# Moving a third of the one-hot source rows in the edge-count loop from the vector engine to the scalar engine

A Trainium2 kernel in raw Bass, reviewed for correctness before it was run.

## The reference

~~~python
import numpy as np
import jax
import jax.numpy as jnp
def _softmax(x, axis=-1):
    return jax.nn.softmax(x, axis=axis)
def _gelu(x):
    return jax.nn.gelu(x, approximate=True)
def _silu(x):
    return jax.nn.silu(x)
def _sigmoid(x):
    return jax.nn.sigmoid(x)
def _layernorm(x, axis=-1, eps=1e-05):
    m = jnp.mean(x, axis=axis, keepdims=True)
    v = jnp.var(x, axis=axis, keepdims=True)
    return (x - m) / jnp.sqrt(v + eps)
def _scatter_add(tgt, idx, src, axis=0):
    return tgt.at[idx].add(src)
def _segment_sum(src, seg, n):
    return jax.ops.segment_sum(src, seg, n)
kernel_name = 'mk_gnn_resnorm_d2_gnn_r32_b1bfe8'
def setup_inputs(seed: int=0):
    np.random.seed(seed)
    _w = jnp.asarray
    def _rec_inputs():
        import jax
        import jax.numpy as jnp
        _gk = jax.random.key(seed)
        x = -0.0004402 + 1 * jax.random.normal(jax.random.fold_in(_gk, 1), (3125, 16), jnp.float32)
        src = jax.random.randint(jax.random.fold_in(_gk, 2), (100000,), 0, 3125, jnp.int32)
        dst = jnp.minimum((3125 * jax.random.uniform(jax.random.fold_in(_gk, 3), (100000,)) ** 2.0).astype(jnp.int32), 99999)
        _o = jnp.argsort(dst, stable=True)
        src = src[_o]
        dst = dst[_o]
        edge_attr_16 = -3.57403e-05 + 0.999761 * jax.random.normal(jax.random.fold_in(_gk, 12), (100000, 16), jnp.float32)
        return (x, src, dst, edge_attr_16)
    x, src, dst, edge_attr_16 = _rec_inputs()
    def _L0_gnn_setup():
        import jax, jax.numpy as jnp
        import numpy as np
        N_NODES = 30000
        N_EDGES = 9375
        IN_FEATS = 16
        OUT_FEATS = 16
        EDGE_DIM = 16
        key = jax.random.key(seed)
        ks = jax.random.split(key, 8)
        feat = jax.random.normal(ks[0], (N_NODES, IN_FEATS), dtype=jnp.float32)
        efeat = jax.random.normal(ks[1], (N_EDGES, EDGE_DIM), dtype=jnp.float32)
        W_msg = jax.random.normal(ks[2], (EDGE_DIM, IN_FEATS * OUT_FEATS), dtype=jnp.float32) * 0.1
        b_msg = jnp.zeros((IN_FEATS * OUT_FEATS,), dtype=jnp.float32)
        W_attn = jax.random.normal(ks[3], (EDGE_DIM, IN_FEATS * OUT_FEATS), dtype=jnp.float32) * 0.1
        b_attn = jnp.zeros((IN_FEATS * OUT_FEATS,), dtype=jnp.float32)
        src = jax.random.randint(ks[4], (N_EDGES,), 0, N_NODES, dtype=jnp.int32)
        dst = jax.random.randint(ks[5], (N_EDGES,), 0, N_NODES, dtype=jnp.int32)
        return {'feat': feat, 'efeat': efeat, 'W_msg': W_msg, 'b_msg': b_msg, 'W_attn': W_attn, 'b_attn': b_attn, 'src': src, 'dst': dst}
    _L0_gnn_all = _L0_gnn_setup()
    _L0_gnn_in = {k: v for k, v in _L0_gnn_all.items() if k in ('W_msg', 'b_msg', 'W_attn', 'b_attn')}
    del _L0_gnn_all
    def _L1_gnn_setup():
        import jax, jax.numpy as jnp
        import numpy as np
        N_NODES = 6250
        N_EDGES = 100000
        F_IN = 16
        N_CLASSES = 16
        def _gin_conv(x, src, dst, eps, wa, ba, wb, bb, n_nodes):
            agg = jax.ops.segment_sum(x[src], dst, num_segments=n_nodes)
            h = (1.0 + eps) * x + agg
            h = jax.nn.relu(h @ wa + ba) @ wb + bb
            return h
        key = jax.random.key(seed)
        ks = jax.random.split(key, 8)
        s = 1.0 / np.sqrt(F_IN)
        return {'x': jax.random.normal(ks[0], (N_NODES, F_IN), dtype=jnp.float32), 'edge_index': jax.random.randint(ks[1], (2, N_EDGES), 0, N_NODES, dtype=jnp.int32), 'eps1': jnp.zeros((), dtype=jnp.float32), 'w1a': jax.random.normal(ks[2], (F_IN, 16), dtype=jnp.float32) * s, 'b1a': jnp.zeros((16,), dtype=jnp.float32), 'w1b': jax.random.normal(ks[3], (16, 16), dtype=jnp.float32) * 0.25, 'b1b': jnp.zeros((16,), dtype=jnp.float32), 'eps2': jnp.zeros((), dtype=jnp.float32), 'w2a': jax.random.normal(ks[4], (16, N_CLASSES), dtype=jnp.float32) * 0.25, 'b2a': jnp.zeros((N_CLASSES,), dtype=jnp.float32), 'w2b': jax.random.normal(ks[5], (N_CLASSES, N_CLASSES), dtype=jnp.float32) * 0.25, 'b2b': jnp.zeros((N_CLASSES,), dtype=jnp.float32)}
    _L1_gnn_all = _L1_gnn_setup()
    _L1_gnn_in = {k: v for k, v in _L1_gnn_all.items() if k in ('eps1', 'w1a', 'b1a', 'w1b', 'b1b', 'eps2', 'w2a', 'b2a', 'w2b', 'b2b')}
    del _L1_gnn_all
    return {'x': x, 'src': src, 'dst': dst, 'edge_attr_16': edge_attr_16, 'L0_gnn_W_msg': _L0_gnn_in['W_msg'], 'L0_gnn_b_msg': _L0_gnn_in['b_msg'], 'L0_gnn_W_attn': _L0_gnn_in['W_attn'], 'L0_gnn_b_attn': _L0_gnn_in['b_attn'], 'L1_gnn_eps1': _L1_gnn_in['eps1'], 'L1_gnn_w1a': _L1_gnn_in['w1a'], 'L1_gnn_b1a': _L1_gnn_in['b1a'], 'L1_gnn_w1b': _L1_gnn_in['w1b'], 'L1_gnn_b1b': _L1_gnn_in['b1b'], 'L1_gnn_eps2': _L1_gnn_in['eps2'], 'L1_gnn_w2a': _L1_gnn_in['w2a'], 'L1_gnn_b2a': _L1_gnn_in['b2a'], 'L1_gnn_w2b': _L1_gnn_in['w2b'], 'L1_gnn_b2b': _L1_gnn_in['b2b']}
def reference(x, src, dst, edge_attr_16, L0_gnn_W_msg, L0_gnn_b_msg, L0_gnn_W_attn, L0_gnn_b_attn, L1_gnn_eps1, L1_gnn_w1a, L1_gnn_b1a, L1_gnn_w1b, L1_gnn_b1b, L1_gnn_eps2, L1_gnn_w2a, L1_gnn_b2a, L1_gnn_w2b, L1_gnn_b2b):
    import jax
    import jax.numpy as jnp
    def _L0_gnn_ref(feat, efeat, W_msg, b_msg, W_attn, b_attn, src, dst):
        import jax, jax.numpy as jnp
        import numpy as np
        N_NODES = 30000
        N_EDGES = 9375
        IN_FEATS = 16
        OUT_FEATS = 16
        EDGE_DIM = 16
        N, in_f = feat.shape
        E = efeat.shape[0]
        w_m = (efeat @ W_msg + b_msg).reshape(E, in_f, -1)
        w_a = (efeat @ W_attn + b_attn).reshape(E, in_f, -1)
        h_src = feat[src][:, :, None]
        e1 = w_m * h_src
        e2 = w_a * h_src
        seg_max = jax.ops.segment_max(e2, dst, num_segments=N)
        ex = jnp.exp(e2 - seg_max[dst])
        denom = jax.ops.segment_sum(ex, dst, num_segments=N)
        attn = ex / denom[dst]
        ft = jax.ops.segment_sum(e1 * attn, dst, num_segments=N)
        return ft.sum(axis=1)
    def _L1_gnn_ref(x, edge_index, eps1, w1a, b1a, w1b, b1b, eps2, w2a, b2a, w2b, b2b):
        import jax, jax.numpy as jnp
        import numpy as np
        N_NODES = 6250
        N_EDGES = 100000
        F_IN = 16
        N_CLASSES = 16
        def _gin_conv(x, src, dst, eps, wa, ba, wb, bb, n_nodes):
            agg = jax.ops.segment_sum(x[src], dst, num_segments=n_nodes)
            h = (1.0 + eps) * x + agg
            h = jax.nn.relu(h @ wa + ba) @ wb + bb
            return h
        src, dst = (edge_index[0], edge_index[1])
        n = x.shape[0]
        h = jax.nn.relu(_gin_conv(x, src, dst, eps1, w1a, b1a, w1b, b1b, n))
        h = _gin_conv(h, src, dst, eps2, w2a, b2a, w2b, b2b, n)
        return jax.nn.log_softmax(h, axis=1)
    edge_index = jnp.stack([src, dst])
    x = _layernorm(x + _L0_gnn_ref(x, edge_attr_16, L0_gnn_W_msg, L0_gnn_b_msg, L0_gnn_W_attn, L0_gnn_b_attn, src, dst), axis=-1)
    x = _layernorm(x + _L1_gnn_ref(x, edge_index, L1_gnn_eps1, L1_gnn_w1a, L1_gnn_b1a, L1_gnn_w1b, L1_gnn_b1b, L1_gnn_eps2, L1_gnn_w2a, L1_gnn_b2a, L1_gnn_w2b, L1_gnn_b2b), axis=-1)
    return x
_drawn_inputs = setup_inputs
def setup_inputs(seed=0):
    import zlib
    import numpy as np
    out = dict(_drawn_inputs(seed))
    spreads = {'L0_gnn_b_msg': (0.0, 0.1),
     'L0_gnn_b_attn': (0.0, 0.1),
     'L1_gnn_b1a': (0.0, 0.8),
     'L1_gnn_b1b': (0.0, 0.549),
     'L1_gnn_b2a': (0.0, 2.0),
     'L1_gnn_b2b': (0.0, 2.0)}
    factors = {}
    for name, (base, spread) in spreads.items():
        noise = np.random.default_rng([zlib.crc32(name.encode()), seed]).standard_normal(out[name].shape)
        drawn = base * np.exp(spread * noise) if base else spread * noise
        out[name] = jnp.asarray(drawn.astype(out[name].dtype))
    for name, factor in factors.items():
        out[name] = (out[name] * factor).astype(out[name].dtype)
    return out
~~~

## The kernel before

This version passed the check below.

Parts that the change does not touch are left out, as marked.

~~~python
from contextlib import ExitStack
import concourse.bass as bass
from concourse import mybir
F32 = mybir.dt.float32
BF16 = mybir.dt.bfloat16
FP16 = mybir.dt.float16
I32 = mybir.dt.int32
ALU = mybir.AluOpType
ACT = mybir.ActivationFunctionType
AX = mybir.AxisListType
P = 128
N = 3125
E = 100000
F = 16
C = F * F
NT = -(-N // P)
NP = NT * P
G = 8
PAIRS = G // 2
GROUPS = (E + N * (G - 1)) // G
T = -(-GROUPS // (3 * P)) * 3
S = T * P
ROW = 102
KROWS = 100
SR = 256
SROWS = -(-E // SR)
STEPS = -(-(T + NT) // 4) * 4
WIN = 20
NW = NP // WIN
WG = 16
CW = WIN * NT
EU = 3
UNITS = -(-E // (EU * P))
RT = E // (EU * P) + NW
RC = -(-RT // P)
LOOPS = ((E // G) // (3 * P) + 1, T // 3)
JOINS = ((E // G // P + NT + 3) // 4, STEPS // 4)
CH = 3 * P
BIG = 1.0e30
FAR = 3.0e38
FLAG = N
PREP = 8
PP = 125
PC = E // PP // PREP
EPS = 1e-5
EXACT = 256
BLOCKS = [(n0, min(512, NP - n0)) for n0 in range(0, NP, 512)]
NB = len(BLOCKS)
# ... lines 49 to 52 left out
def program(nc, x, src, dst, ef, w_msg, b_msg, w_att, b_att, gin, out):
    with ExitStack() as ctx:
        def sem(name):
            return ctx.enter_context(nc.semaphore(name))
        def sb(name, shape, dt, at=ctx):
            return at.enter_context(nc.sbuf_tensor(name, shape, dt))
        def dram(name, shape, dt):
            return nc.dram_tensor(name, shape, dt).ap()
# ... lines 61 to 73 left out
        quad = ctx.enter_context(nc.psum_tensor("quad", [P, 4, 512], F32))
        bank = [quad[:, i, :] for i in range(4)] + [ctx.enter_context(nc.psum_tensor(f"bank{i}", [P, 512], F32)) for i in range(4, 8)]
# ... lines 76 to 182 left out
        levelx = ExitStack()
        x_sb = sb("x_sb", [P, NT, F], F32, levelx)
        sum0 = sb("sum0", [P, NT, F], F32, levelx)
        square0 = sb("square0", [P, NT, F], F32, levelx)
        levelx.close()
        ginx = ExitStack()
        cnt = sb("cnt", [P, NT, NP], BF16, ginx)
        zero_b = sb("zero_b", [P, CW], BF16, ginx)
        gw = sb("gw", [3 * F, 2, F], F32, ginx)
        gwe = sb("gwe", [F, 2, F], F32, ginx)
        gb = sb("gb", [F + 1, 2, F], F32, ginx)
        gba = sb("gba", [F, 2], F32, ginx)
        geps = sb("geps", [F, 2], F32, ginx)
        left = sb("left", [P, CW], BF16, ginx)
        full = sb("full", [P, CW], F32, ginx)
        left_any = sb("left_any", [P, CW], BF16, ginx)
        left_p = sb("left_p", [P, 1], F32, ginx)
        left_1 = sb("left_1", [1, 1], F32, ginx)
        flag = sb("flag", [1, 1], I32, ginx)
        wins = ExitStack()
        hot_lo = sb("hot_lo", [P, EU, P], BF16, wins)
        hot_key = sb("hot_key", [P, EU, CW], BF16, wins)
        key_s = sb("key_s", [P, EU, RT], F32, wins)
        lo_s = sb("lo_s", [P, EU, RT], F32, wins)
        wins.close()
        convs = ExitStack()
        xs = sb("xs", [P, NT, 3, F], BF16, convs)
        xr = sb("xr", [P, NT, F], F32, convs)
        xt = sb("xt", [F, 2, 512], F32, convs)
        agg = sb("agg", [3 * F, 2, 512], F32, convs)
        ut = sb("ut", [F + 1, 2, 512], F32, convs)
        left_sums = sb("left_sums", [3 * F, WIN], F32, convs)
        extra = sb("extra", [3 * F, 512], F32, convs)
        hn = sb("hn", [P, NT, F], F32, convs)
        hn2 = sb("hn2", [P, NT, F], F32, convs)
        convs.close()
        ginx.close()
        (
            const_ready, pool_step, dve_step, in_x, in_last, in_src, pad_out, last_ready, last_bcast,
            rows_found, search_in, start_ready, start_turned, start_kept, start_out, row_in, row_ready,
            row_out, nm_in, nm_turned, scatter_ready, scattered, table_in, carry_ready, carry_turned,
            carry_scanned, carry_back, owner_ready, owner_out, owner_in, fence_ready, fence_out,
            owners_turned, tables_ready, w_in, w_split, w_out, wk_ready, wk_bcast, er_in, er_ready, er_turned,
            fill_ready, rows_high, rows_resid, rows_mid, rows_done, x_out, pre_fill, flag_done, rows_turned,
            eft_done, slot_product, slot_scored, max_taken, shifted, exp_done, weighed, sum_done, max_turned,
            max_kept, sums_kept, fence_in, scan_done, back_done, scans_ready, mc_done, node_max_turned,
            sub_done, wexp_done, wmul_done, own_done, node_ps, node_add, ln_var, ln_sd, x1_ready, hot_ready,
            hot_used, win_ps, win_ev, gin_in, xs_ready, conv_ps, conv_ev, xt_ps, xt_ev, hid_ps, hid_ev, map2,
            lsm_e, lsm_s, lsm_l, y_ready, out_done, zero_ready, x_zero, iters_bcast, units_ready, src_out, left_made, acc_zero,
            tile_hot_ready, step_owners, left_ready, left_or, left_out, left_past, any_ready, any_turned,
            flag_ready, zeros_out, left_in, left_ps, left_kept, sums_out, extra_in, agg_ready
        ) = [sem(n) for n in (
            "const_ready pool_step dve_step in_x in_last in_src pad_out last_ready last_bcast rows_found "
            "search_in start_ready start_turned start_kept start_out row_in row_ready row_out nm_in nm_turned "
            "scatter_ready scattered table_in carry_ready carry_turned carry_scanned carry_back owner_ready "
            "owner_out owner_in fence_ready fence_out owners_turned tables_ready w_in w_split w_out wk_ready "
            "wk_bcast er_in er_ready er_turned fill_ready rows_high rows_resid rows_mid rows_done x_out pre_fill "
            "flag_done rows_turned eft_done slot_product slot_scored max_taken shifted exp_done weighed sum_done "
            "max_turned max_kept sums_kept fence_in scan_done back_done scans_ready mc_done node_max_turned "
            "sub_done wexp_done wmul_done own_done node_ps node_add ln_var ln_sd x1_ready hot_ready hot_used "
            "win_ps win_ev gin_in xs_ready conv_ps conv_ev xt_ps xt_ev hid_ps hid_ev map2 lsm_e lsm_s lsm_l "
            "y_ready out_done zero_ready x_zero iters_bcast units_ready src_out left_made acc_zero tile_hot_ready step_owners left_ready "
            "left_or left_out left_past any_ready any_turned flag_ready zeros_out left_in left_ps left_kept "
            "sums_out extra_in agg_ready").split()]
        ef_ld = [sem(f"ef_ld{i}") for i in range(2)]
        rows_out = [sem(f"rows_out{i}") for i in range(2)]
        blk_in = [sem(f"blk_in{i}") for i in range(3)]
        h_in = [sem(f"h_in{i}") for i in range(3)]
        spill_out = [sem(f"spill_out{i}") for i in range(3)]
        md_in = [sem(f"md_in{i}") for i in range(4)]
        def scores(b, j, n):
            return em[:, b, j:j + n, :, 0, :].rearrange("p j i o -> p (j i) o")
        def messages(b, j, n):
            return em[:, b, j:j + n, :, 1, :].rearrange("p j i o -> p (j i) o")
        def loops(eng):
            return eng.value_load(counts[0:1, 0:1], min_val=LOOPS[0] - 3, max_val=LOOPS[1] - 3) + 3
        def joins(eng):
            return eng.value_load(counts[0:1, 1:2], min_val=JOINS[0] - 3, max_val=JOINS[1] - 3) + 3
        def dense_windows(eng):
            return eng.value_load(counts[0:1, 2:3], min_val=0, max_val=NW - 1) + 1
        def window_iters(engine, v):
            return nc.values_load_multi_w_load_instructions(win_iter[0:1, bass.ds(WG * v, WG + 1)], [engine], min_val=0,
                                                            max_val=RT)[1]
        block = ctx.enter_context(nc.Block())
        @block.sync
        def _(sp):
# ... lines 269 to 276 left out
            sp.dma_start(dst_rows[SROWS:SROWS + 1, :], pads_i[0:1, :]).then_inc(pad_out, 16)
            sp.dma_start(src_rows[0:SROWS - 1, :], src[0:(SROWS - 1) * SR].rearrange("(r c) -> r c", c=SR)).then_inc(src_out, 16)
            sp.dma_start(src_rows[SROWS - 1:SROWS, 0:last], src[(SROWS - 1) * SR:E].rearrange("(a c) -> a c", a=1)).then_inc(src_out, 16)
            sp.dma_start(src_rows[SROWS - 1:SROWS, last:SR], pads_i[0:1, 0:SR - last]).then_inc(src_out, 16)
            sp.dma_start(src_rows[SROWS:SROWS + 1, :], pads_i[0:1, :]).then_inc(src_out, 16)
            sp.dma_start(x_table[0:N, :], x).then_inc(x_out, 16)
            sp.dma_start(x_table[FLAG:FLAG + N, :].rearrange("(p r) f -> p (r f)", p=PP), ones_t[:, :]).then_inc(x_out, 16)
# ... lines 284 to 310 left out
            def spill(t, b):
                sp.wait_ge(sums_kept, t + 1)
                sp.dma_start(group_sums[bass.ds(t, 1)].rearrange("a p c -> p (a c)"), spb[:, b, :]).then_inc(spill_out[b], 16)
            for t in range(3):
                spill(t, t)
# ... lines 316 to 324 left out
            def load(k, b):
                ge(sp, node_ps, k - 3)
                sp.nop(nofuse=True)
                tile = sp.value_load(step_tile[0:1, bass.ds(k, 1)], min_val=0, max_val=T - 1)
                sp.dma_start(md[:, b, :], group_sums[bass.ds(tile, 1)].rearrange("a p c -> p (a c)")).then_inc(md_in[b], 16)
            for k in range(4):
                load(k, k)
            with sp.Fori(1, joins(sp)) as i:
                for b in range(4):
                    load(4 * i + b, b)
            sp.wait_ge(x_zero, 1)
            sp.dma_start(x_sb[:, 0:NT - 1, :], x[0:(NT - 1) * P, :].rearrange("(t p) f -> p t f", p=P)).then_inc(in_x, 16)
            sp.dma_start(x_sb[0:N - (NT - 1) * P, NT - 1, :], x[(NT - 1) * P:N, :]).then_inc(in_x, 16)
# ... lines 338 to 349 left out
            with sp.Fori(0, hw) as w:
                sp.wait_ge(left_ready, w + 1)
                sp.nop(nofuse=True)
                sp.dma_start(full_d[bass.ds(w, 1)].rearrange("a p c -> p (a c)"), full[:, :]).then_inc(left_out, 16)
            sp.wait_ge(flag_ready, 1)
            some = sp.value_load(flag[0:1, 0:1], min_val=0, max_val=1)
            with sp.If(some == 1):
                sp.wait_ge(left_out, 16 * hw + 16)
                sp.nop(nofuse=True)
                for k in range(NP // 200):
                    sp.dma_start(extra_d[:, k * 200:(k + 1) * 200], zero_b[0:3 * F, 0:400].bitcast(F32)).then_inc(zeros_out, 16)
                sp.wait_ge(zeros_out, 16 * (NP // 200))
                for c in range(2):
                    with sp.Fori(0, hw) as w:
                        sp.dma_start(full[:, :], full_d[bass.ds(w, 1)].rearrange("a p c -> p (a c)")).then_inc(left_in, 16)
                        sp.wait_ge(left_kept, hw * c + w + 1)
                        sp.nop(nofuse=True)
                        sp.dma_start(extra_d[:, bass.ds(w * WIN, WIN)], left_sums[:, :]).then_inc(sums_out, 16)
                        sp.wait_ge(sums_out, (hw * c + w) * 16 + 16)
                        sp.nop(nofuse=True)
                    for q, (n0, n) in enumerate(BLOCKS):
                        ge(sp, agg_ready, c * NB + q)
                        sp.dma_start(extra[:, 0:n], extra_d[:, n0:n0 + n]).then_inc(extra_in, 16)
            sp.wait_ge(y_ready, 1)
            sp.dma_start(out[0:(NT - 1) * P, :].rearrange("(t p) f -> p t f", p=P), hn[:, 0:NT - 1, :]).then_inc(out_done, 16)
            sp.dma_start(out[(NT - 1) * P:N, :], hn[0:N - (NT - 1) * P, NT - 1, :]).then_inc(out_done, 16)
            sp.wait_ge(out_done, 32)
        @block.gpsimd
        def _(pool):
# ... lines 379 to 441 left out
            def gather(t, b, i):
# ... lines 443 to 446 left out
                srcs = blk[:, b, :, :].rearrange("p g r -> p (g r)").bitcast(I32)\
                    .rearrange("p (g r) -> p g r", g=G)[:, :, KROWS // 2]
                pool.tensor_tensor(idxi[:, b, :], srcs, empty[:, bass.ds(t * G, G)], ALU.add).then_inc(pool_step, 1)
                pool.wait_ge(pool_step, base + 2 * t + 3)
                pool.nop(nofuse=True)
                for j in range(G):
                    pool.indirect_dma_start(hb[:, b, j, :], None, x_table,
                                            bass.IndirectOffsetOnAxis(ap=idxi[:, b, j:j + 1], axis=0)).then_inc(h_in[b], 16)
            n3 = loops(pool)
            n4 = joins(pool)
# ... lines 457 to 467 left out
            past = -(-(S + 1) * 2 // (8 * C)) + 1
            pool.memset(acc[:, past:NT + 1, :], 0.0).then_inc(acc_zero, 1)
            pool.wait_ge(scans_ready, 1)
            pool.memset(acc[:, 2:past, :], 0.0).then_inc(acc_zero, 1)
            pool.wait_ge(mc_done, 4 * n4)
            pool.nop(nofuse=True)
            pool.memset(x_sb[:, :, :], 0.0).then_inc(x_zero, 1)
        @block.tensor
        def _(pe):
# ... lines 477 to 481 left out
            pe.wait_ge(row_ready, 1)
            pe.matmul(bank[7][:, 0:NW + 1], ones_row[0:1, :], r_row[0:1, :], start=True, stop=True).then_inc(iters_bcast, 1)
            pe.wait_ge(nm_in, 64)
            for k in range(4):
# ... lines 486 to 497 left out
            mm.then_inc(owners_turned, 1)
            pe.wait_ge(tile_hot_ready, 1)
            pe.matmul(bank[6][:, 2 * STEPS:3 * STEPS], gs[:, 0, :], tile_hot[:, :], start=True, stop=True).then_inc(step_owners, 1)
            pe.wait_ge(er_ready, 1)
            for k in range(2):
# ... lines 503 to 587 left out
            def join(k, b, more=True):
                if more:
                    turn_back(k + 2, (b + 2) % 4)
                to_nodes(k, b)
            for k in range(2):
                turn_back(k, k)
            for k in range(4):
                join(k, k)
            with pe.Fori(1, n4 - 1) as i:
                for b in range(4):
                    join(4 * i + b, b)
            for b in range(4):
                join(4 * n4 - 4 + b, b, b < 2)
            pe.wait_ge(zero_ready, 1)
            def windows(v):
                iters = window_iters(mybir.EngineType.PE, v)
                for b in range(WG):
                    w = WG * v + b
                    ge(pe, win_ev, w - 3)
                    ge(pe, left_past, w - 3)
                    pe.nop(nofuse=True)
                    pe.matmul(bank[b % 4][:, 0:CW], zero_b[:, 0:P], zero_b[:, :], start=True, stop=False)
                    with pe.Fori(iters[b], iters[b + 1]) as r:
                        for q in range(EU):
                            pe.wait_ge(hot_ready, EU * r + q + 1)
                            pe.matmul(bank[b % 4][:, 0:CW], hot_lo[:, q, :], hot_key[:, q, :], start=False, stop=False).then_inc(hot_used, 1)
                    pe.matmul(bank[b % 4][:, 0:CW], zero_b[:, 0:P], zero_b[:, :], start=False, stop=True).then_inc(win_ps, 1)
            windows(0)
            with pe.Fori(1, NW // WG) as v:
                windows(v)
            pe.wait_ge(any_ready, 1)
            pe.transpose(bank[6][0:1, 0:P], left_p[:, :], identf[:, :]).then_inc(any_turned, 1)
            pe.wait_ge(flag_ready, 1)
            some = pe.value_load(flag[0:1, 0:1], min_val=0, max_val=1)
            def left_products(c):
                with pe.If(some == 1):
                    hw = dense_windows(pe)
                    with pe.Fori(0, hw) as w:
                        pe.wait_ge(left_made, hw * c + w + 1)
                        for h in range(NT):
                            mm = pe.matmul(bank[6][0:3 * F, 0:WIN], xs[:, h, :, :].rearrange("p a f -> p (a f)"),
                                           left[:, :].rearrange("p (n h) -> p h n", h=NT)[:, h, :], start=(h == 0), stop=(h == NT - 1))
                        mm.then_inc(left_ps, 1)
            pe.wait_ge(win_ev, NW)
            pe.wait_ge(gin_in, 16 * 16)
            def neighbours(c, q):
                k, (n0, n) = c * NB + q, BLOCKS[q]
                ge(pe, xt_ev, k - 1)
                for t in range(n0 // P, (n0 + n) // P):
# ... lines 637 to 643 left out
            def map_first(c, q):
# ... lines 645 to 649 left out
                pe.matmul(bank[4 + k % 2][0:F, 0:n], gw[:, c, :], agg[:, k % 2, 0:n], start=True, stop=False)
                pe.matmul(bank[4 + k % 2][0:F, 0:n], gwe[:, c, :], xt[:, k % 2, 0:n], start=False, stop=True).then_inc(hid_ps, 1)
            def map_second(c, q):
                k, (n0, n) = c * NB + q, BLOCKS[q]
# ... lines 654 to 669 left out
        def _(act):
# ... lines 671 to 676 left out
            def raise_rows(c):
# ... lines 678 to 680 left out
                act.activation(rows[:, b, :, 0:3 * F].rearrange("p e (k f) -> p e k f", k=3),
                               ef_in[:, b, :, :].unsqueeze(2).to_broadcast([PP, PC, 3, F]), ACT.Copy).then_inc(rows_high, 1)
                act.wait_ge(rows_resid, c + 1)
                act.activation(rows[:, b, :, 3 * F:5 * F].rearrange("p e (k f) -> p e k f", k=2),
                               resid[:, :, :].unsqueeze(2).to_broadcast([PP, PC, 2, F]), ACT.Copy).then_inc(rows_mid, 1)
                if c + 2 < PREP:
                    act.wait_ge(rows_high, c + 1)
# ... lines 688 to 706 left out
            def flags(t, b, i):
                act.wait_ge(blk_in[b], 16 * (i + 1))
                act.nop(nofuse=True)
                act.activation(blk[:, b, :, KROWS - 1], empty[:, bass.ds(t * G, G)], ACT.Copy).then_inc(flag_done, 1)
            def keep_turned(t, b):
                act.wait_ge(rows_turned, t + 1)
                ge(act, slot_product, PAIRS * (t - 2))
                act.activation(eft[:, b, :, :].rearrange("p g e -> p (g e)"), turned[0:KROWS, :], ACT.Copy).then_inc(eft_done, 1)
            def exps(t, b):
                for q in range(2):
                    act.wait_ge(shifted, 2 * t + q + 1)
                    act.activation(scores(b, 4 * q, 4), scores(b, 4 * q, 4), ACT.Exp).then_inc(exp_done, 1)
            def keep_max(t, b):
                act.wait_ge(max_turned, t + 1)
                act.nop(nofuse=True)
                act.activation(mt[:, :, bass.ds(t * P, P)], bank[6][:, 0:2 * P].rearrange("p (h g) -> p h g", h=2),
                               ACT.Copy).then_inc(max_kept, 1)
            def keep_sums(t, b, i):
                act.wait_ge(sum_done, t + 1)
                ge(act, spill_out[b], 16 * i)
                act.activation(spb[:, b, C:3 * C], bank[5][:, :], ACT.Copy).then_inc(sums_kept, 1)
            def step(t, b, i, before=3, left=3):
                if left >= 2:
# ... lines 730 to 754 left out
            def maxima(k, b):
                ge(act, node_max_turned, k - 3)
                act.nop(nofuse=True)
                tile = act.value_load(step_tile[0:1, bass.ds(k, 1)], min_val=0, max_val=T - 1)
                act.nop(nofuse=True)
                act.activation(mc[:, b, :, :], mt[:, :, bass.ds(tile * P, P)], ACT.Copy).then_inc(mc_done, 1)
            def factors(k, b):
                act.wait_ge(sub_done, k + 1)
                act.activation(md[:, b, 0:C], md[:, b, 0:C], ACT.Exp).then_inc(wexp_done, 1)
            for k in range(3):
                maxima(k, k)
            for k in range(4):
                maxima(k + 3, (k + 3) % 4)
                factors(k, k)
            with act.Fori(1, n4 - 1) as i:
                for b in range(4):
                    maxima(4 * i + b + 3, (b + 3) % 4)
                    factors(4 * i + b, b)
            maxima(4 * n4 - 1, 3)
            for b in range(4):
                factors(4 * n4 - 4 + b, b)
            act.wait_ge(ln_var, 1)
            act.activation(st2[:, :], st1[:, :], ACT.Sqrt).then_inc(ln_sd, 1)
            act.wait_ge(zero_ready, 1)
            hw = dense_windows(act)
            def windows(v):
                for b in range(WG):
                    w = WG * v + b
                    act.wait_ge(win_ps, w + 1)
                    act.nop(nofuse=True)
                    act.activation(cnt[:, :, bass.ds(w * WIN, WIN)],
                                   bank[b % 4][:, 0:CW].rearrange("p (n h) -> p h n", h=NT), ACT.Copy).then_inc(win_ev, 1)
                    with act.If(w < hw):
                        act.wait_ge(left_out, w * 16 + 16)
                        act.nop(nofuse=True)
                        act.activation(full[:, :], bank[b % 4][:, 0:CW], ACT.Copy).then_inc(left_ready, 1)
                        act.wait_ge(left_ready, w + 1)
                        act.nop(nofuse=True)
                    act.sem_inc(left_past, 1)
            windows(0)
            with act.Fori(1, NW // WG) as v:
                windows(v)
            for c in range(2):
                for q in range(NB + 1):
                    if q < NB:
                        k, n = c * NB + q, BLOCKS[q][1]
                        act.wait_ge(xt_ps, k + 1)
                        ge(act, hid_ps, k - 1)
                        act.activation(xt[:, k % 2, 0:n], bank[k % 2][0:F, 0:n], ACT.Copy).then_inc(xt_ev, 1)
                        act.wait_ge(conv_ps, k + 1)
                        act.activation(agg[:, k % 2, 0:n], bank[2 + k % 2][0:3 * F, 0:n], ACT.Copy).then_inc(conv_ev, 1)
                    if q >= 1:
                        k, n = c * NB + q - 1, BLOCKS[q - 1][1]
                        act.wait_ge(hid_ps, k + 1)
                        ge(act, map2, k - 1)
                        act.activation(ut[0:F, k % 2, 0:n], bank[4 + k % 2][0:F, 0:n], ACT.Relu, bias=gba[:, c:c + 1]).then_inc(hid_ev, 1)
            act.wait_ge(lsm_e, 1)
            act.activation(hn[:, :, :], hn2[:, :, :], ACT.Exp).then_inc(lsm_s, 1)
            act.wait_ge(lsm_e, 2)
            act.activation(st2[:, :], st1[:, :], ACT.Ln).then_inc(lsm_l, 1)
            act.wait_ge(ln_var, 2)
            act.activation(st2[:, :], st1[:, :], ACT.Sqrt).then_inc(ln_sd, 1)
        @block.vector
        def _(dve):
            done = [0]
            def link(ins):
                done[0] += 1
# ... lines 822 to 855 left out
            dve.scalar_tensor_tensor(out=start_nm[:, :], in0=found_r[:, :], scalar=float(SR), in1=start_nm[:, :],
                                     op0=ALU.mult, op1=ALU.add).then_inc(start_ready, 1)
            dve.wait_ge(start_turned, 1)
            dve.tensor_copy(start_t[:, :], bank[1][0:NT, 0:P]).then_inc(start_kept, 1)
# ... lines 860 to 903 left out
            link(dve.tensor_copy(step_tile[:, :], kst[:, :]))
            dve.tensor_scalar(kwin[:, :], kwin[:, :], float(P), None, ALU.mult).then_inc(wk_ready, 1)
            rid = node_id[:, 0:RC]
            dve.wait_ge(iters_bcast, 1)
            link(dve.tensor_tensor(past_win[:, :, :], bank[7][:, 0:NW + 1].unsqueeze(1).to_broadcast([P, RC, NW + 1]),
                                   rid.unsqueeze(2).to_broadcast([P, RC, NW + 1]), ALU.is_le))
            link(dve.tensor_reduce(iter_win[:, :], past_win[:, :, :], AX.X, ALU.add))
            link(dve.tensor_tensor(unit_f[:, :], rid, iter_win[:, :], ALU.subtract))
            link(dve.scalar_tensor_tensor(out=unit_q[:, :, :], in0=unit_f[:, :].unsqueeze(2).to_broadcast([P, RC, EU]),
                                          scalar=float(EU), in1=unit_q[:, :, :], op0=ALU.mult, op1=ALU.add))
            dve.tensor_scalar(unit_i[:, :, :], unit_q[:, :, :], float(2 * SROWS), None, ALU.min).then_inc(units_ready, 1)
            link(dve.tensor_scalar(iter_win[:, :], iter_win[:, :], float(CW), -float(CW), ALU.mult, ALU.add))
            dve.wait_ge(nm_turned, 1)
# ... lines 917 to 931 left out
            dve.tensor_scalar(tile_hot[:, :], bank[6][0:T, STEPS:2 * STEPS], node_id[0:T, 0:1], None,
                              ALU.is_equal).then_inc(tile_hot_ready, 1)
            dve.wait_ge(table_in, 16)
            for k in range(4):
# ... lines 936 to 945 left out
            dve.tensor_scalar(gs[:, 3, :], gs[:, 3, :], carry_b[:, 3:4], None, ALU.max).then_inc(owner_ready, 1)
            dve.wait_ge(er_in, 16 * RC * EU * 2)
            lows, keys = (er[:, k, :, :].bitcast(F32) for k in range(2))
            link(dve.tensor_scalar(keys, er[:, 1, :, :], float(NT), None, ALU.mult))
# ... lines 950 to 956 left out
            link(dve.tensor_tensor(own_p[:, :], own_p[:, :], gs[:, 0, :], ALU.not_equal))
            dve.tensor_scalar(fence_r[:, :], own_p[:, :], -FAR, None, ALU.mult).then_inc(fence_ready, 1)
            dve.wait_ge(owners_turned, 1)
            link(dve.tensor_copy(gm[:, :, :], bank[5][:, 0:4 * T].rearrange("p (k t) -> p k t", k=4)))
# ... lines 961 to 966 left out
            link(dve.tensor_scalar(empty[:, :], eslot[:, :, :].rearrange("p t g -> p (t g)"), float(FLAG), None, ALU.mult))
            dve.wait_ge(step_owners, 1)
            link(dve.tensor_copy(step_own[:, :], bank[6][:, 0:STEPS]))
            link(dve.tensor_tensor(step_own[:, :], bank[6][:, 2 * STEPS:3 * STEPS], step_own[:, :], ALU.subtract))
# ... lines 971 to 985 left out
            def score(t, b, q):
                dve.wait_ge(slot_product, PAIRS * t + q + 1)
                dve.tensor_tensor(em[:, b, 2 * q:2 * q + 2, :, :, :].rearrange("p j i a o -> p (j i) (a o)"),
                                  quad[:, 2 * q % 4:2 * q % 4 + 2, :].rearrange("p j (i c) -> p (j i) c", i=F),
                                  hb[:, b, 2 * q:2 * q + 2, :].rearrange("p j i -> p (j i)").unsqueeze(2).to_broadcast([P, 2 * F, 2 * F]),
                                  ALU.mult).then_inc(slot_scored, 1)
            def weigh(t, b, q):
                dve.wait_ge(exp_done, 2 * t + q + 1)
                dve.tensor_tensor(messages(b, 4 * q, 4), messages(b, 4 * q, 4), scores(b, 4 * q, 4), ALU.mult).then_inc(weighed, 1)
            def step(t, b, i, before=3):
                dve.wait_ge(h_in[b], 16 * G * (i + 1))
# ... lines 997 to 1044 left out
            dve.sem_inc(scans_ready, 1)
            dve.memset(acc[:, 0:2, :], 0.0).then_inc(acc_zero, 1)
            def tile_factors(k, b, i):
                ge(dve, node_ps, k - 3)
                dve.nop(nofuse=True)
                dve.tensor_scalar(own_hot[:, b, :], iotaf[:, :], step_own[:, bass.ds(k, 1)], None,
                                  ALU.is_equal).then_inc(own_done, 1)
                dve.wait_ge(md_in[b], 16 * (i + 1))
                dve.wait_ge(node_max_turned, k + 1)
                dve.tensor_tensor(md[:, b, 0:C], md[:, b, 0:C], bank[b][:, 0:C], ALU.subtract).then_inc(sub_done, 1)
            def scale(k, b):
                dve.wait_ge(wexp_done, k + 1)
                dve.wait_ge(own_done, k + 1)
                sums = md[:, b, C:3 * C].rearrange("p (i a o) -> p i a o", i=F, a=2)
                dve.tensor_tensor(sums, sums, md[:, b, 0:C].rearrange("p (i o) -> p i o", i=F).unsqueeze(2)
                                  .to_broadcast([P, F, 2, F]), ALU.mult).then_inc(wmul_done, 1)
            def add_nodes(k, b):
                if isinstance(k, int) and k == 0:
                    dve.wait_ge(acc_zero, 3)
                win = dve.value_load(step_win[0:1, bass.ds(k, 1)], min_val=0, max_val=NT)
                dve.wait_ge(node_ps, k + 1)
# ... lines 1066 to 1092 left out
                link(dve.tensor_tensor(n2, n2, d1, ALU.mult))
                link(dve.tensor_tensor(n1, n1, n2, ALU.add))
                link(dve.tensor_tensor(d1, d1, d2, ALU.mult))
            num, den = num[:, :, 0:part, :], den[:, :, 0:part, :]
            link(dve.reciprocal(den, den))
            link(dve.tensor_tensor(num, num, den, ALU.mult))
            link(dve.tensor_reduce(sum0[:, :, :], num.rearrange("p t i o -> p t o i"), AX.X, ALU.add))
            dve.wait_ge(in_x, 32)
            link(dve.tensor_tensor(sum0[:, :, :], sum0[:, :, :], x_sb[:, :, :], ALU.add))
            def layernorm(result, v, square, n, ready):
                link(dve.tensor_reduce(st1[:, :], v[:, :, :], AX.X, ALU.add))
                link(dve.tensor_scalar(st1[:, :], st1[:, :], 1.0 / F, None, ALU.mult))
                link(dve.tensor_tensor(v[:, :, :], v[:, :, :], st1[:, :].unsqueeze(2).to_broadcast([P, NT, F]), ALU.subtract))
                link(dve.tensor_tensor(square[:, :, :], v[:, :, :], v[:, :, :], ALU.mult))
                link(dve.tensor_reduce(st1[:, :], square[:, :, :], AX.X, ALU.add))
                link(dve.tensor_scalar(st1[:, :], st1[:, :], 1.0 / F, EPS, ALU.mult, ALU.add))
                dve.sem_inc(ln_var, 1)
                dve.wait_ge(ln_sd, n)
                link(dve.reciprocal(st2[:, :], st2[:, :]))
                link(dve.tensor_tensor(result[:, :, :], v[:, :, :], st2[:, :].unsqueeze(2).to_broadcast([P, NT, F]), ALU.mult))
                dve.sem_inc(ready, 1)
            layernorm(x1, sum0, square0, 1, x1_ready)
            link(dve.tensor_copy(key_s[:, :, :], key_r[:, :, :]))
            link(dve.tensor_copy(lo_s[:, :, :], lo_r[:, :, :]))
            link(dve.memset(left_any[:, :], 0.0))
            dve.memset(zero_b[:, :], 0.0).then_inc(zero_ready, 1)
            dve.sem_inc(left_out, 16)
            dve.sem_inc(left_or, 1)
            hw = dense_windows(dve)
            for r in range(RT):
                for q in range(EU):
                    ge(dve, hot_used, EU * (r - 1) + q + 1)
                    dve.tensor_scalar(hot_lo[:, q, :], iota_lo[:, :], lo_s[:, q, r:r + 1], None, ALU.is_equal)
                    dve.tensor_scalar(hot_key[:, q, :], iota_key[:, :], key_s[:, q, r:r + 1], None,
                                      ALU.is_equal).then_inc(hot_ready, 1)
            dve.wait_ge(win_ev, NW)
            with dve.Fori(0, hw) as w:
                dve.wait_ge(left_or, w + 1)
                dve.nop(nofuse=True)
                dve.scalar_tensor_tensor(out=left_any[:, :].rearrange("p (n h) -> p n h", h=NT),
                                         in0=cnt[:, :, bass.ds(w * WIN, WIN)].rearrange("p h n -> p n h"), scalar=float(EXACT),
                                         in1=left_any[:, :].rearrange("p (n h) -> p n h", h=NT),
                                         op0=ALU.is_ge, op1=ALU.max).then_inc(left_or, 1)
            dve.wait_ge(left_or, hw + 1)
            dve.tensor_reduce(left_p[:, :], left_any[:, :], AX.X, ALU.max).then_inc(any_ready, 1)
            dve.wait_ge(any_turned, 1)
            link(dve.tensor_reduce(left_1[:, :], bank[6][0:1, 0:P], AX.X, ALU.max))
            dve.tensor_copy(flag[:, :], left_1[:, :]).then_inc(flag_ready, 1)
            dve.wait_ge(flag_ready, 1)
            some = dve.value_load(flag[0:1, 0:1], min_val=0, max_val=1)
            def add_left(c):
                with dve.If(some == 1):
                    with dve.Fori(0, hw) as w:
                        dve.wait_ge(left_in, (hw * c + w) * 16 + 16)
                        dve.nop(nofuse=True)
                        dve.tensor_tensor(left[:, :].rearrange("p (n h) -> p n h", h=NT),
                                          full[:, :].rearrange("p (n h) -> p n h", h=NT),
                                          cnt[:, :, bass.ds(w * WIN, WIN)].rearrange("p h n -> p n h"), ALU.subtract).then_inc(left_made, 1)
                        dve.wait_ge(left_ps, hw * c + w + 1)
                        dve.tensor_copy(left_sums[:, :], bank[6][0:3 * F, 0:WIN]).then_inc(left_kept, 1)
                    for q, (n0, n) in enumerate(BLOCKS):
                        k = c * NB + q
# ... lines 1155 to 1176 left out
            dve.tensor_tensor(hn2[:, :, :], hn2[:, :, :], st1[:, :].unsqueeze(2).to_broadcast([P, NT, F]),
                              ALU.subtract).then_inc(lsm_e, 1)
            dve.wait_ge(lsm_s, 1)
            dve.tensor_reduce(st1[:, :], hn[:, :, :], AX.X, ALU.add).then_inc(lsm_e, 1)
            dve.wait_ge(lsm_l, 1)
            link(dve.tensor_tensor(hn2[:, :, :], hn2[:, :, :], st2[:, :].unsqueeze(2).to_broadcast([P, NT, F]), ALU.subtract))
            link(dve.tensor_tensor(hn2[:, :, :], hn2[:, :, :], x1[:, :, :], ALU.add))
            layernorm(hn, hn2, hn, 2, y_ready)
def kernel(**inputs):
# ... lines 1186 to 1190 left out
    for name, value in inputs.items():
# ... lines 1192 to 1195 left out
        a[name] = nc.dram_tensor(f"in_{name}", v.shape, mybir.dt.from_np(v.dtype), kind="ExternalInput").ap()
    out = nc.dram_tensor("out_0", (N, F), F32, kind="ExternalOutput").ap()
# ... lines 1198 to 1203 left out
~~~

## The change

The edge-count loop builds a one-hot row tile and a one-hot key tile for every 128 edges and multiplies them into per-window counts. The vector engine made all of these tiles, so the change hands the row tile of every third slot to the scalar engine, which forms `Relu(1 - (iota - lo)^2)` with a Square and a Relu. The new semaphores `lo_ready` and `sq_done` hand that tile over, and `hot_used` starts at `EU` so every wait on it has one form. The scalar engine evicts window w-1 after making the rows of window w, so the tensor engine is not held up.

~~~diff
--- before.py
+++ after.py
@@ -203,8 +203,11 @@
         hot_lo = sb("hot_lo", [P, EU, P], BF16, wins)
         hot_key = sb("hot_key", [P, EU, CW], BF16, wins)
         key_s = sb("key_s", [P, EU, RT], F32, wins)
         lo_s = sb("lo_s", [P, EU, RT], F32, wins)
+        minus_lo = sb("minus_lo", [P, RT], F32, wins)
+        hot_sq = sb("hot_sq", [P, P], BF16, wins)
+        one_col = sb("one_col", [P, 1], F32, wins)
         wins.close()
         convs = ExitStack()
         xs = sb("xs", [P, NT, 3, F], BF16, convs)
         xr = sb("xr", [P, NT, F], F32, convs)
@@ -227,9 +230,9 @@
             eft_done, slot_product, slot_scored, max_taken, shifted, exp_done, weighed, sum_done, max_turned,
             max_kept, sums_kept, fence_in, scan_done, back_done, scans_ready, mc_done, node_max_turned,
             sub_done, wexp_done, wmul_done, own_done, node_ps, node_add, ln_var, ln_sd, x1_ready, hot_ready,
             hot_used, win_ps, win_ev, gin_in, xs_ready, conv_ps, conv_ev, xt_ps, xt_ev, hid_ps, hid_ev, map2,
-            lsm_e, lsm_s, lsm_l, y_ready, out_done, zero_ready, x_zero, iters_bcast, units_ready, src_out, left_made, acc_zero,
+            lsm_e, lsm_s, lsm_l, y_ready, out_done, zero_ready, x_zero, iters_bcast, units_ready, src_out, lo_ready, sq_done, left_made, acc_zero,
             tile_hot_ready, step_owners, left_ready, left_or, left_out, left_past, any_ready, any_turned,
             flag_ready, zeros_out, left_in, left_ps, left_kept, sums_out, extra_in, agg_ready
         ) = [sem(n) for n in (
             "const_ready pool_step dve_step in_x in_last in_src pad_out last_ready last_bcast rows_found "
@@ -240,9 +243,9 @@
             "flag_done rows_turned eft_done slot_product slot_scored max_taken shifted exp_done weighed sum_done "
             "max_turned max_kept sums_kept fence_in scan_done back_done scans_ready mc_done node_max_turned "
             "sub_done wexp_done wmul_done own_done node_ps node_add ln_var ln_sd x1_ready hot_ready hot_used "
             "win_ps win_ev gin_in xs_ready conv_ps conv_ev xt_ps xt_ev hid_ps hid_ev map2 lsm_e lsm_s lsm_l "
-            "y_ready out_done zero_ready x_zero iters_bcast units_ready src_out left_made acc_zero tile_hot_ready step_owners left_ready "
+            "y_ready out_done zero_ready x_zero iters_bcast units_ready src_out lo_ready sq_done left_made acc_zero tile_hot_ready step_owners left_ready "
             "left_or left_out left_past any_ready any_turned flag_ready zeros_out left_in left_ps left_kept "
             "sums_out extra_in agg_ready").split()]
         ef_ld = [sem(f"ef_ld{i}") for i in range(2)]
         rows_out = [sem(f"rows_out{i}") for i in range(2)]
@@ -608,8 +611,10 @@
                     pe.nop(nofuse=True)
                     pe.matmul(bank[b % 4][:, 0:CW], zero_b[:, 0:P], zero_b[:, :], start=True, stop=False)
                     with pe.Fori(iters[b], iters[b + 1]) as r:
                         for q in range(EU):
+                            if q == EU - 1:
+                                pe.wait_ge(lo_ready, r + 2)
                             pe.wait_ge(hot_ready, EU * r + q + 1)
                             pe.matmul(bank[b % 4][:, 0:CW], hot_lo[:, q, :], hot_key[:, q, :], start=False, stop=False).then_inc(hot_used, 1)
                     pe.matmul(bank[b % 4][:, 0:CW], zero_b[:, 0:P], zero_b[:, :], start=False, stop=True).then_inc(win_ps, 1)
             windows(0)
@@ -776,25 +781,38 @@
             act.wait_ge(ln_var, 1)
             act.activation(st2[:, :], st1[:, :], ACT.Sqrt).then_inc(ln_sd, 1)
             act.wait_ge(zero_ready, 1)
             hw = dense_windows(act)
-            def windows(v):
+            act.sem_inc(lo_ready, 1)
+            def keep_counts(w, b):
+                act.wait_ge(win_ps, w + 1)
+                act.nop(nofuse=True)
+                act.activation(cnt[:, :, bass.ds(w * WIN, WIN)],
+                                   bank[b % 4][:, 0:CW].rearrange("p (n h) -> p h n", h=NT), ACT.Copy).then_inc(win_ev, 1)
+                with act.If(w < hw):
+                    act.wait_ge(left_out, w * 16 + 16)
+                    act.nop(nofuse=True)
+                    act.activation(full[:, :], bank[b % 4][:, 0:CW], ACT.Copy).then_inc(left_ready, 1)
+                    act.wait_ge(left_ready, w + 1)
+                    act.nop(nofuse=True)
+                act.sem_inc(left_past, 1)
+            def windows(v, first=False):
+                iters = window_iters(mybir.EngineType.Activation, v)
                 for b in range(WG):
                     w = WG * v + b
-                    act.wait_ge(win_ps, w + 1)
-                    act.nop(nofuse=True)
-                    act.activation(cnt[:, :, bass.ds(w * WIN, WIN)],
-                                   bank[b % 4][:, 0:CW].rearrange("p (n h) -> p h n", h=NT), ACT.Copy).then_inc(win_ev, 1)
-                    with act.If(w < hw):
-                        act.wait_ge(left_out, w * 16 + 16)
+                    with act.Fori(iters[b], iters[b + 1]) as r:
+                        act.wait_ge(lo_ready, r + 1)
                         act.nop(nofuse=True)
-                        act.activation(full[:, :], bank[b % 4][:, 0:CW], ACT.Copy).then_inc(left_ready, 1)
-                        act.wait_ge(left_ready, w + 1)
-                        act.nop(nofuse=True)
-                    act.sem_inc(left_past, 1)
-            windows(0)
+                        act.activation(hot_sq[:, :], iota_lo[:, :], ACT.Square, bias=minus_lo[:, bass.ds(r, 1)]).then_inc(sq_done, 1)
+                        act.wait_ge(sq_done, r + 1)
+                        act.wait_ge(hot_used, EU * r + EU)
+                        act.activation(hot_lo[:, EU - 1, :], hot_sq[:, :], ACT.Relu, bias=one_col[:, :], scale=-1.0).then_inc(lo_ready, 1)
+                    if b >= 1 or not first:
+                        keep_counts(w - 1, (b + 3) % 4)
+            windows(0, True)
             with act.Fori(1, NW // WG) as v:
                 windows(v)
+            keep_counts(NW - 1, 3)
             for c in range(2):
                 for q in range(NB + 1):
                     if q < NB:
                         k, n = c * NB + q, BLOCKS[q][1]
@@ -1113,17 +1131,21 @@
                 dve.sem_inc(ready, 1)
             layernorm(x1, sum0, square0, 1, x1_ready)
             link(dve.tensor_copy(key_s[:, :, :], key_r[:, :, :]))
             link(dve.tensor_copy(lo_s[:, :, :], lo_r[:, :, :]))
+            link(dve.tensor_scalar(minus_lo[:, :], lo_r[:, EU - 1, :], -1.0, None, ALU.mult))
+            link(dve.memset(one_col[:, :], 1.0))
+            dve.sem_inc(hot_used, EU)
             link(dve.memset(left_any[:, :], 0.0))
             dve.memset(zero_b[:, :], 0.0).then_inc(zero_ready, 1)
             dve.sem_inc(left_out, 16)
             dve.sem_inc(left_or, 1)
             hw = dense_windows(dve)
             for r in range(RT):
                 for q in range(EU):
-                    ge(dve, hot_used, EU * (r - 1) + q + 1)
-                    dve.tensor_scalar(hot_lo[:, q, :], iota_lo[:, :], lo_s[:, q, r:r + 1], None, ALU.is_equal)
+                    dve.wait_ge(hot_used, EU * r + q + 1)
+                    if q < EU - 1:
+                        dve.tensor_scalar(hot_lo[:, q, :], iota_lo[:, :], lo_s[:, q, r:r + 1], None, ALU.is_equal)
                     dve.tensor_scalar(hot_key[:, q, :], iota_key[:, :], key_s[:, q, r:r + 1], None,
                                       ALU.is_equal).then_inc(hot_ready, 1)
             dve.wait_ge(win_ev, NW)
             with dve.Fori(0, hw) as w:
~~~

## The check

The check is the build for the chip, then a run in the instruction-level simulator with its race detector on. The run must end, and the outputs must be finite and agree with the reference within bounds. The ways it can end:

A. it passes
B. a data race: two accesses to the same memory (SBUF, PSUM or DRAM) that nothing orders, a PSUM bank conflict among them
C. a semaphore race: a wait that different increments can meet, or an increment or clear that is not ordered with a wait and can change what the wait sees
D. deadlock or hang: instructions wait on each other for ever, whether the build finds the cycle, the simulator stops, or the run times out
E. NaN or inf turns up in an output or on the way
F. wrong values: finite, but they differ from the reference by more than the check allows
G. a read of memory that was never written or still holds another tile's data, or an access out of bounds
H. the build refuses the kernel: no space, an operand or instruction that the hardware rules do not allow, or a check of the builder such as low-precision accumulation
I. the chip stops the program with an error

## The review, before the run

Sizes: RT = 260 + 160 = 420, NW = 160, WG = 16, EU = 3, CW = 500.

**`hot_used`.** DVE adds 3 once (`dve.sem_inc(hot_used, EU)`), before the memset that raises `zero_ready`. PE waits on `zero_ready` before its first matmul, so the seed precedes every PE increment. DVE's wait for 3r+q+1 means 3(r-1)+q+1 real matmuls, so matmul (r-1, q) is done. That is the old condition. ACT's wait for 3r+3 means 3r real matmuls, so the last reader of `hot_lo[:, 2, :]` is done. At r = 0 the seed alone satisfies both.

**`lo_ready`.** ACT seeds 1 and each Relu adds 1. Square r waits for r+1, so Relu r-1 has finished reading `hot_sq`. PE waits for r+2 before the q = 2 matmul, so Relu r has landed. All increments come from ACT, and Relu 0 follows a wait that the seed meets.

**`sq_done`.** One increment per Square. The Relu waits for r+1, which closes the same-engine read-after-write on `hot_sq`.

**`hot_ready`.** DVE still increments it for all three q, through the `hot_key` write, so PE's count of 3r+q+1 holds. DVE no longer writes `hot_lo[:, 2, :]`, which leaves ACT as its only writer.

**Deadlock.** While ACT makes rows for window w it has evicted windows 0 to w-2, so `win_ev` = w-1. PE needs only w-3 to open window w. ACT's iteration r needs PE finished with r-1, and PE's q = 2 needs ACT's iteration r. There is no cycle. `keep_counts(w - 1, ...)` waits for a window whose rows are all already made. Both engines take their trip bounds from the same `win_iter` entries, so empty windows agree. DVE's largest need, 3(RT-1) real matmuls, is unchanged from the version that passed.

**Eviction counts.** 15 in the first group, 9 × 16 in the loop and 1 at the end make 160, matching `win_ev` ≥ NW. For b = 0 the bank is (0+3)%4 = 3, right for window 16v-1. The last call uses bank 3, and 159 % 4 = 3. Re-use of a bank by window w+3 waits for `win_ev` ≥ w and `left_past` ≥ w, so there is no PSUM overlap. The `full`/`left_out` handshake keeps its order.

**Aliasing and space.** `wins` grows from about 13.8 KB to 15.8 KB per partition. `convs`, at the same base, needs about 21.6 KB, so the peak does not rise. The new tiles lie under `ut`. ACT, PE and SP writes to that stack come later, and DVE waits for `win_ev` ≥ NW. The chain Relu → `lo_ready` → PE → `win_ps` → last copy → `win_ev` orders ACT's last reads before it.

**Uninitialised reads.** `minus_lo` and `one_col` are written under `link`, before `zero_ready`, which ACT waits on. `hot_sq` is always written first.

**Numerics.** For integer row numbers the square is 0, 1 or at least 4. Rounding to BF16 keeps 0 and 1 exact and cannot bring a larger square down to 1. The Relu therefore gives exactly 1 or 0, the same as `is_equal`. Padding rows with integer row numbers give the same as `is_equal` too.

**Builder.** The register-indexed bias `minus_lo[:, bass.ds(r, 1)]` has a DVE counterpart, `step_own[:, bass.ds(k, 1)]`, used as a pointer scalar. The `nop(nofuse=True)` precedes it as elsewhere. ACT now holds 17 loop bounds plus `v`, `r` and `hw`, slightly more than PE holds in its copy of the nest. The semaphore total is about 137, below the 256 on the core in the Trainium skill's overview page, of which some are reserved.

**Least trust.** The dynamic bias operand and the register load on ACT come first. Next is the unseen placement of `lo_r`, which is read again after `key_s` and `lo_s` are written and while `minus_lo` is being written. An overlap there would corrupt rows, but nothing shown suggests one.

Chances: A 83%, B 4%, C 2%, D 2%, E 1%, F 3%, G 1%, H 4%, I 0%.

Forecast: A.

## The result

The version passed the check. It also gave the right result on a Trainium2 chip.

## Which parts matter

Each of these was run through the same check:

- the change without its part at lines 612 to 612 (from `pe.wait_ge(hot_ready, EU * r + q + 1)`) of the kernel before: failed with a data race ("RaceCondition: Single-core race (core 0) / READ(hot_lo) without proper synchronization with prior op WRITE(hot_lo) which is Activation instruction #988, but this READ is only synchronized with Activation instructions through #986. / Prior Instruction I-4626 : ACT Activation wait:S[hot_used]>=R[Activation_tmp_4623] out=[dt.bfloat16@hot_lo_set+256:[[384, 128], [1, 128]]] in=[dt.bfloat16@hot_sq_set:[[128, 128], [1, 128]], dt.float32@one_col_set:[[1, 128], [1, 1]], -1, 0] func=ActivationFunctionType.Relu  update:S[lo_ready]++1")
- the change without its part at lines 780 to 797 (from `def windows(v):`) of the kernel before: deadlocked ("DeadlockException: Deadlock detected! / simulate(): machine quiescent with 17 timeline(s) still parked — deadlock: /   core 0 I-1997: parked on SemWait { wait: SyncWait { sync_type: semaphore, id: 200, ant_name: Some("lo_ready"), wait_mode: sem_ge_reg, wait_value: None, wait_reg: Some("PE_tmp_1993") }, receive_overhead_ns: 12 }")
- the change without its part at lines 1117 to 1125 (from `link(dve.memset(left_any[:, :], 0.0))`) of the kernel before: read memory that it had not written, or went out of bounds ("RuntimeError: Attempt to read data for sbuf tensor minus_lo (id: 118) accessed memory that's potentially conflicting with /   - md (line 58, ")

## Why

**The row tile of slot 2, writer ACT and reader PE.** The Relu writes `hot_lo[:, EU - 1, :]` and increments `lo_ready`. PE waits with `pe.wait_ge(lo_ready, r + 2)` before its q = 2 matmul. ACT seeds 1 and each Relu adds 1, so r + 2 means that Relus 0 to r have finished.

The run without this wait decides the point. It failed with a data race on `hot_lo`, where the read lacked synchronisation with an ACT Relu whose output is `hot_lo_set+256`. Rows there are 384 elements long, so offset 256 is slot 2 of three. `hot_ready` alone does not cover the tile, because DVE no longer writes that slot and raises `hot_ready` after the `hot_key` write. A wait for r + 1 would count the seed as a Relu and leave row r uncovered (not run).

**The supply of `lo_ready`.** In PE's code the q = 0 and q = 1 matmuls of a trip come first, then the `lo_ready` wait, then the q = 2 matmul. Every increment stands in the ACT part. With that part out, `lo_ready` stays at 0 while PE asks for at least 2. That run ended with PE parked on `lo_ready`, and no instruction was left that could release it.

**Order inside ACT.** `keep_counts(w - 1, (b + 3) % 4)` follows the rows of window w. Its wait, `act.wait_ge(win_ps, w + 1)` inside the function, is for a window whose rows are already made. If window w were evicted before its own rows, ACT would wait on `win_ps`, which PE raises only after matmuls that need those rows. A non-empty window would then hang (not run).

The evictions count 15 + 9 × 16 + 1 = 160 = NW, which meets `dve.wait_ge(win_ev, NW)`.

**Re-use of the buffers.** ACT's `act.wait_ge(hot_used, EU * r + EU)` means 3r real matmuls after the seed of 3. The matmul that last read slot 2 is therefore done before the Relu overwrites it. `hot_sq` is guarded both ways: `sq_done` for the Relu's read, and `lo_ready` at r + 1 for the next Square's write. Neither wait was taken out alone (not run).

The seed `dve.sem_inc(hot_used, EU)` stands before the memset that raises `zero_ready`, and PE waits for `zero_ready` before the first matmul of the count loop. Without the seed, DVE's first wait would precede its first `hot_ready`, PE's first real matmul would wait on that, and neither could move (not run alone).

**Set-up of the operands.** `minus_lo` and `one_col` are written before `zero_ready`, on which ACT waits. The run without the DVE part failed on a read of `minus_lo` whose bytes could still be those of `md`. Inside the loop the first Square waits for the `lo_ready` seed of 1 and not for `hot_used`, so it is not held back by the missing `hot_used` seed. That run also shows that the new tile lies over older data, so the write is necessary.

**Numerics.** For integer rows the square is 0, 1 or at least 4, and `Relu(1 - square)` is then 1 or 0. `hot_sq` is BF16, so a square of 1 that is off by one fp32 step rounds back to 1. The Trainium skill's ScalarE page gives square a budget of 1 ULP.

**Not settled.** Of the waits, PE's `lo_ready` wait was the one taken out alone, so the others rest on counting and on the passing run under the race detector. The placement of `md`, `lo_r` and `iota_lo` is in lines left out.

## On a chip

A simulator pass leaves open whether the ScalarE tables for Square and Relu give clean zeros and ones on silicon. The result shown closes this for the run made: the version also gave the right result on a Trainium2 chip. Nothing shown covers other inputs or repeated runs.

## The review in hindsight

The forecast was right. The deciding step was counting `lo_ready`: "All increments come from ACT", with PE asking for r+2. Two runs with a part left out confirm that the wait is needed and that ACT supplies it, one as a race on slot 2 and one as PE parked on that semaphore.

There is one real gap. The paragraph on aliasing looks only at the later stack, "The new tiles lie under `ut`", and never asks whose bytes the new tiles take over. The third run names `md` as an earlier owner of `minus_lo`'s memory. The review needed the order from the last use of `md` to the `minus_lo` write. The printed code gives part of it: DVE waits on `node_ps` in `add_nodes` before it reaches the layer norm and the `link` that writes `minus_lo`. The rest is in lines left out.

A small slip is "ACT, PE and SP writes to that stack". The tensor engine writes only PSUM.

The numerics paragraph treats the square as exact. It did not ask what the activation table returns for 1; an error of one fp32 step there is rounded away by the BF16 `hot_sq`.

## What to carry to other kernels

When one slot of a shared buffer moves to another engine, give the reader a wait on the new writer, count its seed, and give the new writer a wait on the reader's last use of the slot; the old semaphore no longer covers that slot, and the run without the wait raced on exactly that tile. Check that every increment of the new semaphore can happen before the wait it feeds, and place any eviction the new writer also performs after the rows that it depends on. A small operand tile added to a re-used stack needs its write ordered before its first read and after the last use by the earlier owner of those bytes.
